# A change to a kernel

A Trainium2 kernel in Tile for eight cores. Each change is traced through the code before it is run; then its result is given, and at the end why.

## The inputs

From the reference program:

~~~python
kernel_name = 'mk_flamingo_gated_d2_seqx_r4_679b9d'
~~~

The reference program's inputs, by name, type and shape, before any split over the cores:

~~~text
x: bfloat16 [4, 1024, 256]
ctx_768: bfloat16 [4, 77, 192]
g_xattn: bfloat16 [2]
g_ffn: bfloat16 [2]
L0_xattn_Wq: bfloat16 [256, 256]
L0_xattn_bq: bfloat16 [256]
L0_xattn_Wk: bfloat16 [192, 256]
L0_xattn_bk: bfloat16 [256]
L0_xattn_Wv: bfloat16 [192, 256]
L0_xattn_bv: bfloat16 [256]
L0_xattn_Wo: bfloat16 [256, 256]
L0_xattn_bo: bfloat16 [256]
L0_ffn_Wg: bfloat16 [256, 8]
L0_ffn_W1: bfloat16 [8, 256, 1024]
L0_ffn_b1: bfloat16 [8, 1024]
L0_ffn_W2: bfloat16 [8, 1024, 256]
L0_ffn_b2: bfloat16 [8, 256]
L1_xattn_w_q: bfloat16 [256, 1024]
L1_xattn_w_kv: bfloat16 [192, 2048]
L1_xattn_w_out: bfloat16 [1024, 256]
L1_xattn_b_out: bfloat16 [256]
L1_ffn_W_in: bfloat16 [256, 1024]
L1_ffn_b_in: bfloat16 [1024]
L1_ffn_W_out: bfloat16 [1024, 256]
L1_ffn_b_out: bfloat16 [256]
~~~

## The kernel

This version passes the check below. Parts that the changes do not touch are left out, as marked.

~~~python
import contextlib
import concourse.bass as bass
import concourse.tile as tile
from concourse import mybir
from concourse.libnrt import get_dma_mask_from_physical, logical_to_physical_core_id
from concourse.kernels.custom_comms.mesh import tile_mesh_allgather_device
BF = mybir.dt.bfloat16
F32 = mybir.dt.float32
F16 = mybir.dt.float16
I32 = mybir.dt.int32
I16 = mybir.dt.int16
I8 = mybir.dt.int8
U32 = mybir.dt.uint32
ACT = mybir.ActivationFunctionType
ALU = mybir.AluOpType
AX = mybir.AxisListType
ET = mybir.EngineType
GROUPS = [list(range(8))]
KV = 77
SAFE = 128
def input_shard_spec():
    return {
        "x": (("core_a", "core_b"), "hbm", None),
        "ctx_768": (("core_a", "core_b"), None, None),
    }
def kernel(tc, ins, outs):
    nc = tc.nc
    out = outs[0]
    with (
        tc.sbuf_pool(name="const", bufs=1) as cp,
        tc.sbuf_pool(name="work", bufs=1) as wp,
        tc.sbuf_pool(name="rot", bufs=2) as rp,
        tc.psum_pool(name="psA", bufs=2) as pa,
        tc.psum_pool(name="psB", bufs=3) as pb,
        tc.psum_pool(name="psC", bufs=1) as pc,
    ):
        _body(tc, nc, ins, out, cp, wp, rp, pa, pb, pc)
def _body(tc, nc, ins, out, cp, wp, rp, pa, pb, pc):
    ins = {k: v[:] for k, v in ins.items()}
    V, S, G, T = nc.vector, nc.scalar, nc.gpsimd, nc.tensor
    def psA(dtype=F32, shape=None, name="psA"):
        return pa.tile(shape or [128, 2, 512], dtype, name=name, tag="A")
    def psB(dtype=F32, shape=None, name="psB"):
        return pb.tile(shape or [128, 512], dtype, name=name, tag="B")
    def psC(dtype=F32, shape=None, name="psC"):
        return pc.tile(shape or [128, 512], dtype, name=name, tag="C")
    def bg(n=4000):
        return tc.high_priority(offset=-n)
    def ct(shape, dtype, name):
        return cp.tile(shape, dtype, name=name)
    x_sb = ct([128, 4, 256], BF, "x_sb")
    nc.sync.dma_start(out=x_sb[:], in_=ins["x"][0].rearrange("(p c) d -> p c d", c=4))
    ctx_sb = ct([KV, 192], BF, "ctx_sb")
    nc.scalar.dma_start(out=ctx_sb[:], in_=ins["ctx_768"][0])
    def wload(name, k, n, eng=nc.sync, nm=None, cols=None, tag=None):
        src = ins[name]
        p = src.shape[0] // k
        t = cp.tile([p, k, n], BF, name=nm or name, tag=tag or nm or name)
        s = src if cols is None else src[:, cols[0]:cols[1]]
        eng.dma_start(out=t[:], in_=s.rearrange("(k p) n -> p k n", p=p))
        return t
    Wk0 = wload("L0_xattn_Wk", 2, 256, nc.scalar)
    Wq0 = wload("L0_xattn_Wq", 2, 256)
    bst0 = ct([8, 128], BF, "bst0")
    nc.scalar.dma_start(out=bst0[0:2, :], in_=ins["L0_xattn_bq"].rearrange("(m p) -> m p", p=128))
# ... lines 66 to 73 left out
    Wg = wload("L0_ffn_Wg", 2, 8)
    bb = ct([128, 3, 256], BF, "bb")
    for i, nm in enumerate(("L0_xattn_bo", "L1_xattn_b_out", "L1_ffn_b_out")):
        nc.sync.dma_start(out=bb[:, i, :], in_=ins[nm].unsqueeze(0).to_broadcast([128, 256]))
    Wq1 = wload("L1_xattn_w_q", 2, 1024)
    Wkv1 = wload("L1_xattn_w_kv", 2, 2048)
# ... lines 80 to 86 left out
    def load_experts(es):
        for e in es:
            if e % 2 == 0:
                load_experts.grp = cp.tile([128, 4, 2048], BF, name=f"mw{e}", tag=f"mw{e // 2}")
            grp = load_experts.grp
            w1 = grp[:, (e % 2) * 2, :].rearrange("p (k f) -> p k f", k=2)
            nc.sync.dma_start(out=w1, in_=ins["L0_ffn_W1"][e].rearrange("(k p) f -> p k f", p=128))
            w2 = grp[:, (e % 2) * 2 + 1, :].rearrange("p (k f) -> p k f", k=8)
            nc.sync.dma_start(out=w2, in_=ins["L0_ffn_W2"][e].rearrange("(k p) f -> p k f", p=128))
            W1.append(w1)
            W2.append(w2)
    load_experts(range(8))
    Wo1 = wload("L1_xattn_w_out", 8, 256, tag="L1_xattn_w_q")
    S.preload_act_table_set("natural_log_exp_and_others")
    ident = ct([128, 128], BF, "ident")
    G.memset(ident[:], 0.0)
    G.affine_select(out=ident[:], in_=ident[:], compare_op=ALU.not_equal, fill=1.0, base=0,
                    pattern=[[-1, 128]], channel_multiplier=1)
    ident16 = ct([128, 128], F16, "ident16")
# ... lines 106 to 128 left out
    MV = ct([128, 10, 16], BF, "MV")
# ... lines 130 to 134 left out
    U = ct([128, 128], BF, "U")
# ... lines 136 to 138 left out
    iota8 = ct([128, 8], F32, "iota8")
    G.iota(iota8[:], pattern=[[1, 8]], base=0, channel_multiplier=0, allow_small_or_imprecise_dtypes=True)
    iotas = ct([128, 256], F16, "iotas")
    G.iota(iotas[:], pattern=[[1, 256]], base=0, channel_multiplier=0, allow_small_or_imprecise_dtypes=True)
    identf = ct([128, 128], F32, "identf")
    G.tensor_copy(out=identf[:], in_=ident[:])
    zer = ct([128, 512], BF, "zer")
    V.memset(zer[:], 0.0)
    psw = psC()
    for i in range(9):
        T.matmul(psw[:], lhsT=zer[:, 0:128], rhs=zer[:], start=True, stop=True)
    def ln_tiles(nm):
        return (wp.tile([128, 4, 6], F32, name=nm + "st"), wp.tile([128, 4, 2], F32, name=nm + "mv"),
                wp.tile([128, 4], F32, name=nm + "rs"), wp.tile([128, 4], F32, name=nm + "nm"))
    def ln_stats(src, tiles, c):
        st, mv = tiles[0:2]
        V.bn_stats(out=st[:, c, :], in_=src[:, c, :])
        V.bn_aggr(out=mv[:, c, :], in_=st[:, c, :])
    ln_last = [None]
    def ln_rs(tiles, lo, hi):
        st, mv, rs, nm = tiles
        S.activation(rs[:, lo:hi], mv[:, lo:hi, 1], ACT.Ln, bias=eps[:])
        ln_last[0] = S.activation(rs[:, lo:hi], rs[:, lo:hi], ACT.Exp, scale=-0.5)
        V.scalar_tensor_tensor(out=nm[:, lo:hi], in0=mv[:, lo:hi, 0], scalar=-1.0, in1=rs[:, lo:hi],
                               op0=ALU.mult, op1=ALU.mult)
    def ln_apply(src, dst, tiles, c, eng):
        st, mv, rs, nm = tiles
        if eng == "v":
            return V.tensor_scalar(out=dst[:, c, :], in0=src[:, c, :], scalar1=mv[:, c, 0:1], scalar2=rs[:, c:c + 1],
                            op0=ALU.subtract, op1=ALU.mult)
        else:
            S.activation(dst[:, c, :], src[:, c, :], ACT.Identity, bias=nm[:, c:c + 1], scale=rs[:, c:c + 1])
    def groups(ns):
        out = []
        for i, n in enumerate(ns):
            if out and out[-1][2] == n:
                out[-1] = (out[-1][0], i + 1, n)
            else:
                out.append((i, i + 1, n))
        return out
    def cpy(eng, out, in_):
        if eng == "s":
            return S.copy(out=out, in_=in_)
        return V.tensor_copy(out=out, in_=in_)
    def transpose_half(dst, src, h, eng, bias=None, after=None):
        f16 = src.dtype == F16
        ps = psB(F16 if f16 else BF, [128, 2, 512])
        for c in range(2):
            for k in range(2):
                t = T.transpose(ps[:, k, c * 128:(c + 1) * 128], src[:, 2 * h + c, k * 128:(k + 1) * 128],
                            ident16[:] if f16 else ident[:])
        if bias is None:
            with tc.issue_after(after.ins) if after else contextlib.nullcontext():
                return t, cpy(eng, dst[:, :, h * 256:(h + 1) * 256], ps[:, :, 0:256])
        else:
# ... lines 194 to 196 left out
    def regs(engines, src, mn, mxv):
        why = "sums of at most 512 tokens of this core"
        _, vals = nc.values_load_multi_w_load_instructions(
            src, engines=engines, min_val=mn, max_val=mxv, skip_runtime_bounds_check_because=why)
        return vals
    def warm(n, t):
        ps = psC()
        for i in range(n):
            with tc.issue_after(t.ins):
                t = T.matmul(ps[:], lhsT=zer[:, 0:128], rhs=zer[:], start=True, stop=True)
        return t
    def flag(rec, nm, n=64):
        ok = wp.tile([128, n], BF, name=nm + "ok")
        r2 = rec.rearrange("p c h -> p (c h)")
        V.tensor_scalar(out=ok[:], in0=r2, scalar1=1e-30, scalar2=None, op0=ALU.is_ge)
        V.scalar_tensor_tensor(out=ok[:], in0=r2, scalar=1e25, in1=ok[:], op0=ALU.is_le, op1=ALU.mult)
        ps = psB()
        T.matmul(ps[0:1, 0:n], lhsT=ones[:, 0:1], rhs=ok[:], start=True, stop=True)
        fl = wp.tile([1, 1], I32, name=nm + "fl")
        V.tensor_reduce(out=fl[:], in_=ps[0:1, 0:n], axis=AX.X, op=ALU.min)
        return fl
    def unsafe(fl):
        return regs([ET.PE, ET.Activation, ET.DVE], fl[0:1, 0:1], 0, 128)[0] < SAFE
    def softmax_rows(sf, halves):
        n = 16 // halves
        m = wp.tile([128, 16], F32, name="gmax")
        for i in range(halves):
            o = i * 1280 // halves
            sv = sf[:, o:o + n * KV].rearrange("p (h c) -> p h c", c=KV)
            mv = m[:, i * n:(i + 1) * n]
            V.tensor_reduce(out=mv, in_=sv, axis=AX.X, op=ALU.max)
            V.tensor_tensor(out=sv, in0=sv, in1=mv.unsqueeze(2).to_broadcast([128, n, KV]), op=ALU.subtract)
            V.memset(sf[:, o + n * KV:o + 1280 // halves], 0.0)
        pb_ = wp.tile([128, 1280], BF, name="gp", tag="b8a")
        S.activation(pb_[:], sf[:], ACT.Exp)
        return pb_
    ctxT = ct([96, 2, KV], BF, "ctxT")
    psx = psB(BF, [128, 1024])
    for k in range(2):
        T.transpose(psx[0:96, k * 128:k * 128 + KV], ctx_sb[:, k * 96:(k + 1) * 96], ident[0:KV, 0:KV])
    S.copy(out=ctxT[:], in_=psx[0:96, 0:256].rearrange("p (k c) -> p k c", k=2)[:, :, 0:KV])
    V.tensor_copy(out=cpad[:, :, 256:256 + KV], in_=psx[0:96, 0:256].rearrange("p (k c) -> p k c", k=2)[:, :, 0:KV])
    psb = psB(BF, [128, 1024])
    T.transpose(psb[:, 0:8], bst0[:], ident[0:8, 0:8])
    bT0 = ct([128, 8], F32, "bT0")
    V.tensor_copy(out=bT0[:], in_=psb[:, 0:8])
    bqT, bkT, bvT = bT0[:, 0:2], bT0[:, 2:4], bT0[:, 6:8]
    ln0 = ln_tiles("ln0")
    xn0 = wp.tile([128, 4, 256], F16, name="xn0", tag="u1")
    xT0 = wp.tile([128, 2, 512], F16, name="xT0", tag="u2")
# ... lines 247 to 253 left out
    for m in range(2):
        ps = psB()
        for k in range(2):
            T.matmul(ps[:, 0:KV], lhsT=Wk0[:, k, m * 128:(m + 1) * 128], rhs=ctxT[:, k, :], start=k == 0, stop=k == 1)
        kT = rp.tile([128, KV], F16, name="kT0")
        V.tensor_scalar(out=kT[:], in0=ps[:, 0:KV], scalar1=bkT[:, m:m + 1], scalar2=None, op0=ALU.add)
        kb_last = G.tensor_tensor(out=kbd0[:, m, 0:616].rearrange("p (i c) -> p i c", c=KV),
                        in0=kT[:].unsqueeze(1).to_broadcast([128, 8, KV]),
                        in1=M0[:].unsqueeze(2).to_broadcast([128, 8, KV]), op=ALU.mult)
    qT0 = wp.tile([128, 2, 512], F16, name="qT0", tag="u3")
    for m in range(2):
        ps = psB()
        for k in range(2):
            T.matmul(ps[:], lhsT=Wq0[:, k, m * 128:(m + 1) * 128], rhs=xT0[:, k, :], start=k == 0, stop=k == 1)
        V.tensor_scalar(out=qT0[:, m, 0:256], in0=ps[:, 0:256], scalar1=bqT[:, m:m + 1], scalar2=None, op0=ALU.add)
        S.activation(qT0[:, m, 256:512], ps[:, 256:512], ACT.Identity, bias=bqT[:, m:m + 1])
    PT0 = wp.tile([128, 10, 512], BF, name="PT0", tag="pt")
    sc_mm = []
    for jj in range(5):
        ps = psA()
        for a in range(2):
            j = jj * 2 + a
            m, r = divmod(j, 5)
            sc0 = T.matmul(ps[:, a, :], lhsT=kbd0[:, m, r * 128:(r + 1) * 128], rhs=qT0[:, m, :], start=True, stop=True)
        sc_mm.append(sc0)
        S.activation(PT0[:, jj * 2:jj * 2 + 2, :], ps[:], ACT.Exp)
    hr0 = [(128 * j // KV, min(7, (128 * j + 127) // KV)) for j in range(5)]
    Vbd0 = ct([128, 10, 3, 17], F16, "Vbd0")
    for j in range(5):
# ... lines 283 to 285 left out
    for m in range(2):
        ps = psB()
        for j in range(5):
            h0, h1 = hr0[j]
            for h in range(h0, h1 + 1):
                o = 256 + 128 * j - KV * h
                for k in range(2):
                    with tc.issue_after(sc_mm[0].ins):
                        T.matmul(ps[:, j * 48 + (h - h0) * 16:j * 48 + (h - h0) * 16 + 16], lhsT=cpad[:, k, o:o + 128],
                                 rhs=Wv0[:, k, m * 128 + h * 16:m * 128 + h * 16 + 16], start=k == 0, stop=k == 1)
        pv = ps[:, 0:240].rearrange("p (j i d) -> p j i d", j=5, i=3)
        for lo, hi, n in groups([h1 - h0 + 1 for h0, h1 in hr0]):
            cpy("v", Vbd0[:, m * 5 + lo:m * 5 + hi, 0:n, 0:16], pv[:, lo:hi, 0:n, :])
    tg = ct([128, 4], F32, "tg")
    psg = psC()
    T.matmul(psg[:, 0:4], lhsT=ones[0:1, :], rhs=gr[:], start=True, stop=True)
    S.activation(tg[:], psg[:, 0:4], ACT.Exp, scale=2.0)
    V.tensor_scalar(out=tg[:], in0=tg[:], scalar1=1.0, scalar2=None, op0=ALU.add)
    V.reciprocal(tg[:], tg[:])
    V.tensor_scalar(out=tg[:], in0=tg[:], scalar1=-2.0, scalar2=1.0, op0=ALU.mult, op1=ALU.add)
    xTr = wp.tile([128, 2, 512], BF, name="xTr", tag="u5")
    for k in range(2):
        ps = psC(BF, [128, 1024])
        for c in range(4):
            T.transpose(ps[:, c * 128:(c + 1) * 128], x_sb[:, c, k * 128:(k + 1) * 128], ident[:])
        cpy("v", xTr[:, k, :], ps[:, 0:512])
    ps = psC()
    for k in range(2):
        T.matmul(ps[:, 0:8], lhsT=ones[:], rhs=Wg[:, k, :], start=k == 0, stop=k == 1)
    wgf = ct([128, 2, 8], F32, "wgf")
    wgs = ct([128, 2, 2, 8], BF, "wgs")
    V.scalar_tensor_tensor(out=wgf[:], in0=ps[:, 0:8].unsqueeze(1).to_broadcast([128, 2, 8]), scalar=-1.0 / 256.0,
                           in1=Wg[:], op0=ALU.mult, op1=ALU.add)
    V.tensor_copy(out=wgs[:, :, 0, :], in_=wgf[:])
    V.tensor_tensor(out=wgs[:, :, 1, :], in0=wgf[:], in1=wgs[:, :, 0, :], op=ALU.subtract)
    boB = ct([128, 2, 128], BF, "boB")
    V.tensor_copy(out=boB[:], in_=bT0[:, 4:6].unsqueeze(2).to_broadcast([128, 2, 128]))
    woT = ct([128, 2, 256], BF, "woT")
    ps = psC(BF, [128, 1024])
    for k in range(2):
        for m in range(2):
            T.transpose(ps[:, k * 256 + m * 128:k * 256 + (m + 1) * 128], Wo0[:, m, k * 128:(k + 1) * 128], ident[:])
    cpy("v", woT[:], ps[:, 0:512].rearrange("p (k n) -> p k n", k=2))
    ps = psC()
# ... lines 330 to 337 left out
    V.tensor_scalar(out=wwf[:], in0=ps[:, 0:16].rearrange("p (m e) -> p m e", m=2), scalar1=tg[:, 0:1], scalar2=None,
                    op0=ALU.mult)
    V.tensor_copy(out=wws[:, :, 0, :], in_=wwf[:])
    V.tensor_tensor(out=wws[:, :, 1, :], in0=wwf[:], in1=wws[:, :, 0, :], op=ALU.subtract)
    blog = ct([128, 8], F32, "blog")
    V.tensor_scalar(out=blog[:], in0=ps[:, 16:24], scalar1=tg[:, 0:1], scalar2=None, op0=ALU.mult)
# ... lines 344 to 350 left out
    on0 = wp.tile([128, 4, 256], F16, name="on0", tag="u4")
    oT0 = wp.tile([128, 2, 512], F16, name="oT0", tag="u6")
    x1 = wp.tile([128, 4, 256], F32, name="x1", tag="f1")
    wos0 = wp.tile([128, 2, 256], F16, name="wos0")
    with tc.issue_after(kb_last.ins):
        G.tensor_scalar(out=wos0[:], in0=Wo0[:], scalar1=tg[:, 0:1], scalar2=None, op0=ALU.mult)
    xh1 = wp.tile([128, 4, 256], BF, name="xh1")
    ln1 = ln_tiles("ln1")
    xTs = wp.tile([128, 2, 1280], BF, name="xTs")
    G.memset(xTs[:, :, 1024:1280], 0.0)
    rec0 = wp.tile([128, 4, 16], F32, name="rec0")
    def pv0(c):
        ps = psB()
# ... lines 364 to 372 left out
        V.tensor_tensor(out=on0[:, c, :].rearrange("p (h d) -> p h d", d=16), in0=pv[:, :, 0:16],
                        in1=rec.unsqueeze(2).to_broadcast([128, 16, 16]), op=ALU.mult)
# ... lines 375 to 384 left out
    wqT = cp.tile([128, 8, 256], BF, name="wqT", tag="wqT")
    for hf in range(2):
        ps = psB(BF, [128, 4, 256])
# ... lines 388 to 390 left out
        V.tensor_copy(out=wqT[:, hf * 4:(hf + 1) * 4, :], in_=ps[:])
    kT1 = wp.tile([128, 8, KV], BF, name="kT1")
    for hf in range(2):
        ps = psB(F32, [128, 4, 128])
# ... lines 395 to 398 left out
        V.tensor_copy(out=kT1[:, hf * 4:(hf + 1) * 4, :], in_=ps[:, :, 0:KV])
    QK = ct([128, 2, 1280], BF, "QK")
# ... lines 401 to 411 left out
    lg = wp.tile([128, 4, 8], F32, name="lg")
    mx = wp.tile([128, 4, 8], F32, name="mx")
    ix = wp.tile([128, 4, 8], U32, name="ix")
    ixf = wp.tile([128, 4, 2], F32, name="ixf")
    oh = wp.tile([128, 2, 4, 2, 8], BF, name="oh")
    sel = wp.tile([128, 2, 4, 8], BF, name="sel")
    sp = wp.tile([128, 4, 2, 8], F32, name="sp")
    sl = wp.tile([128, 4, 2], F32, name="sl")
    tots = wp.tile([128, 2, 4, 8], F32, name="tots")
    w_last, x_last = [None], [None]
    def wo0(c):
        ps = x1p[:, c, :]
        for k in range(2):
            t = T.matmul(ps, lhsT=oT0[:, k, c * 128:(c + 1) * 128], rhs=wos0[:, k, :], start=False, stop=k == 1,
                         skip_group_check=True)
        return t
    fl0 = []
    gt = wp.tile([128, 4, 2], F32, name="gt")
    oif = wp.tile([128, 8, 8], F32, name="oif")
    V.memset(oif[:, :, 4], 0.0)
    oi = wp.tile([128, 72], I32, name="oi")
    cntf = wp.tile([128, 8], F32, name="cntf")
    Pm = wp.tile([128, 4, 256], BF, name="Pm", tag="u1")
    A0 = wp.tile([128, 4, 2, 256], BF, name="A0")
    def attend(flagged):
        for c in range(4):
            pv0(c)
            if flagged and c == 3:
                fl0.append(flag(rec0[:], "f0"))
            if c % 2:
                transpose_half(oT0, on0, c // 2, None, bvT)
    attend(True)
    with tc.If(unsafe(fl0[0])):
        for c in range(4):
            sf = wp.tile([128, 1280], F32, name="gs", tag="b8c")
            for m in range(2):
                for a in range(2):
                    ps = psB()
                    T.matmul(ps[:, 0:308], lhsT=qT0[:, m, c * 128:(c + 1) * 128], rhs=kbd0[:, m, a * 308:(a + 1) * 308],
                             start=True, stop=True)
                    V.tensor_scalar(out=sf[:, m * 640 + a * 308:m * 640 + (a + 1) * 308], in0=ps[:, 0:308],
                                    scalar1=1e4, scalar2=-1e4, op0=ALU.min, op1=ALU.max)
            pb_ = softmax_rows(sf, 2)
            for m in range(2):
                ps = psB(BF, [128, 1024])
                for j in range(5):
                    T.transpose(ps[:, j * 128:(j + 1) * 128], pb_[:, (m * 5 + j) * 128:(m * 5 + j + 1) * 128], ident[:])
                V.tensor_copy(out=PT0[:, m * 5:m * 5 + 5, c * 128:(c + 1) * 128],
                              in_=ps[:, 0:640].rearrange("p (j t) -> p j t", j=5))
        attend(False)
    Vbd1 = ct([128, 10, 3, 64], BF, "Vbd1")
    hr = []
    for j in range(10):
        hr.append((128 * j // KV, min(15, (128 * j + 127) // KV)))
    def values1(j0, n, eng, after=None):
        ps = psA(F32, [128, 4, 256]) if n == 4 else psB(F32, [128, 2, 256])
        for j in range(j0, j0 + n):
            h0, h1 = hr[j]
            for h in range(h0, h1 + 1):
                o = 256 + 128 * j - KV * h
                for k in range(2):
                    with tc.issue_after(w_last[0].ins):
                        t = T.matmul(ps[:, j - j0, (h - h0) * 64:(h - h0 + 1) * 64], lhsT=cpad[:, k, o:o + 128],
                                     rhs=Wkv1[:, k, 1024 + h * 64:1024 + (h + 1) * 64], start=k == 0, stop=k == 1)
        w_last[0] = t
        def store(after):
            for lo, hi, m in groups([hr[j][1] - hr[j][0] + 1 for j in range(j0, j0 + n)]):
                with tc.issue_after(after.ins) if after else contextlib.nullcontext():
                    cpy(eng, Vbd1[:, j0 + lo:j0 + hi, 0:m, :], ps[:, lo:hi, 0:m * 64].rearrange("p j (i d) -> p j i d", d=64))
        return store
    def route():
        for c in range(4):
            for k in range(2):
                for i in range(2):
                    T.matmul(psl[:, c * 8:c * 8 + 8], lhsT=oT0[:, k, c * 128:(c + 1) * 128], rhs=wws[:, k, i, :],
                             start=False, stop=c + k + i == 5, skip_group_check=True)
        for c in range(4):
            w_last[0] = wo0(c)
        values1(0, 4, "s")(None)
        V.tensor_tensor(out=lg[:], in0=psl[:, 0:32].rearrange("p (c e) -> p c e", e=8),
                        in1=blog[:].unsqueeze(1).to_broadcast([128, 4, 8]), op=ALU.add)
# ... lines 493 to 496 left out
        V.tensor_copy(out=ixf[:], in_=ix[:, :, 0:2])
# ... lines 498 to 500 left out
        sl_ = V.tensor_tensor(out=sel[:], in0=oh[:, :, :, 0, :], in1=oh[:, :, :, 1, :], op=ALU.add)
        psp = psB()
        T.matmul(psp[:, 0:32], lhsT=U[:], rhs=sel[:, 0].rearrange("p c e -> p (c e)"), start=True, stop=False)
        T.matmul(psp[:, 0:32], lhsT=ones[:], rhs=sel[:, 1].rearrange("p c e -> p (c e)"), start=False, stop=True)
        w_last[0] = T.matmul(psp[:, 32:96], lhsT=ones[:], rhs=sel[:].rearrange("p i c e -> p (i c e)"), start=True, stop=True)
        for c in range(4):
            with tc.issue_after(sl_.ins):
                ln_stats(x1p, ln1, c)
            if c % 2:
                ln_rs(ln1, c - 1, c + 1)
        V.tensor_tensor(out=sp[:], in0=oh[:, 0], in1=psp[:, 0:32].rearrange("p (c e) -> p c e", e=8).unsqueeze(2)
                        .to_broadcast([128, 4, 2, 8]), op=ALU.mult)
        V.tensor_reduce(out=sl[:], in_=sp[:], axis=AX.X, op=ALU.add)
        S.copy(out=tots[:], in_=psp[:, 32:96].rearrange("p (i c e) -> p i c e", i=2, c=4))
        values1(4, 2, "s")(ln_last[0])
        w_last[0] = warm(4, w_last[0])
        for c in range(4):
            for i in range(2):
                V.tensor_scalar(out=A0[:, c, i, :], in0=iotas[:], scalar1=sl[:, c, i:i + 1], scalar2=None, op0=ALU.is_equal)
            x_last[0] = S.activation(xh1[:, c, :], x1p[:, c, :], ACT.Identity, bias=ln1[3][:, c:c + 1], scale=ln1[2][:, c:c + 1])
        V.tensor_tensor(out=gt[:], in0=mx[:, :, 0:2], in1=ln1[2][:].unsqueeze(2).to_broadcast([128, 4, 2]), op=ALU.mult)
        S.activation(gt[:], gt[:], ACT.Exp, scale=-1.0)
        G.tensor_copy(out=oif[:, :, 0:4], in_=tots[:, 1].rearrange("p c e -> p e c"))
# ... lines 524 to 528 left out
        for c in range(4):
            G.tensor_tensor(out=Pm[:, c, :], in0=A0[:, c, 0, :], in1=A0[:, c, 1, :], op=ALU.add)
    psb = psC(BF, [128, 1024])
    T.transpose(psb[:, 0:88], bst[:], ident[0:88, 0:88])
    bT = ct([128, 88], F32, "bT")
    V.tensor_copy(out=bT[:], in_=psb[:, 0:88])
    route()
    gcp = []
    for c in range(4):
        ps = psB(F32, [128, 2, 256]) if c < 3 else psC(F32, [128, 2, 256])
        for d in range(2):
            for i in range(2):
                with tc.issue_after(w_last[0].ins):
                    g_mm = T.matmul(ps[:, d, :], lhsT=xh1[:, c, d * 128:(d + 1) * 128], rhs=A0[:, c, i, :], start=i == 0,
                                    stop=i == 1)
        gcp.append(cpy("vsvs"[c], xTs[:, :, c * 256:(c + 1) * 256], ps[:]))
    w_last[0] = g_mm
    v1out = values1(6, 4, "v")
    with tc.issue_after(gcp[3].ins):
        tld = S.preload_act_table_set("gelu_apprx_tanh_and_others")
    cnt_pe = regs([ET.PE], oi[0:1, 64:72], 1, 512)
    cnt_act = regs([ET.Activation], oi[0:1, 64:72], 1, 512)
    cnt_v = regs([ET.DVE], oi[0:1, 64:72], 1, 512)
    yTs = wp.tile([128, 2, 1664], BF, name="yTs", tag="pt")
    yTe = [wp.tile([128, 2, 512 + 128], BF, name=f"yTe{i}", tag=f"y{i}") for i in range(2)]
    xes = [cp.tile([128, 2, 512 + 128], BF, name=f"xe{i}", tag=("kbd0", "Vbd0", "xe2")[i]) for i in range(3)]
    for t in yTe:
        G.memset(t[:], 0.0)
    gs = wp.tile([128, 8], F32, name="gs8")
    last_xcp0 = [None]
    def gates():
        with tc.issue_after(last_xcp0[0].ins):
            V.tensor_scalar(out=gt[:], in0=gt[:], scalar1=1.0, scalar2=None, op0=ALU.add)
        V.reciprocal(gt[:], gt[:])
        gb = wp.tile([128, 4, 2], BF, name="gb")
        V.tensor_copy(out=gb[:], in_=gt[:])
        ps = psC()
        for c in range(4):
            for j in range(2):
                for i in range(2):
                    T.matmul(ps[:, c * 2 + j:c * 2 + j + 1], lhsT=A0[:, c, i, j * 128:(j + 1) * 128], rhs=gb[:, c, i:i + 1],
                             start=i == 0, stop=i == 1)
        V.tensor_scalar(out=gs[:], in0=ps[:, 0:8], scalar1=tg[:, 2:3], scalar2=None, op0=ALU.mult)
    hTs = {}
    cm_last = [None]
    y_last, pe_last = [None], [None]
    def begin(e):
# ... lines 576 to 583 left out
        if e == 0:
            last_xcp0[0] = xcp
            v1out(xcp)
            for h in range(2):
                with tc.issue_after(xcp.ins):
                    cpy("v", x1[:, 2 * h:2 * h + 2, :], x1p[:, 2 * h:2 * h + 2, :])
        hT = wp.tile([128, 8, 512], BF, name="hTe", tag="b8c" if e % 2 == 0 else "b8a")
        return dict(e=e, sp=sp_, sa=sa_, sv=sv_, xe=xe, hT=hT)
    def ffn1(st, f):
        e = st["e"]
        ps = psB()
        for k in range(2):
            pe_last[0] = T.matmul(ps[:].shape_from_register(st["sp"]), lhsT=W1[e][:, k, f * 128:(f + 1) * 128],
                     rhs=st["xe"][:, k, 0:512].shape_from_register(st["sp"]), start=k == 0, stop=k == 1)
        return S.activation(st["hT"][:, f, :].shape_from_register(st["sa"]), ps[:].shape_from_register(st["sa"]),
                            ACT.Gelu_apprx_tanh, bias=b1T[:, e * 8 + f:e * 8 + f + 1])
    def ffn2(st, f):
        e = st["e"]
        if f == 0:
            st["ps"] = psA()
        for d in range(2):
            cm_last[0] = T.matmul(st["ps"][:, d, :].shape_from_register(st["sp"]), lhsT=W2[e][:, f, d * 128:(d + 1) * 128],
                     rhs=st["hT"][:, f, :].shape_from_register(st["sp"]), start=f == 0, stop=f == 7)
    def finish(st):
        e, ps = st["e"], st["ps"]
        off = regs([ET.DVE], oi[0:1, e * 8:e * 8 + 8], 0, 384)
        ye = yTe[e % 2]
        for d in range(2):
            V.tensor_scalar(out=ye[:, d, 0:512].shape_from_register(st["sv"]),
                            in0=ps[:, d, :].shape_from_register(st["sv"]),
                            scalar1=b2T[:, e * 2 + d:e * 2 + d + 1], scalar2=None, op0=ALU.add)
        for c in range(4):
            y_last[0] = V.tensor_copy(out=yTs[:, :, bass.ds(off[c] + c * 384, 128)], in_=ye[:, :, bass.ds(off[4 + c], 128)])
    b1T, b2T, binT = bT[:, 0:64], bT[:, 64:80], bT[:, 80:88]
    def scale_tiles(nm):
        return ct([128, 8], F32, nm + "sc"), ct([128, 8], F32, nm + "iv")
    def scales(sc, iv):
        V.tensor_scalar(out=iv, in0=iv, scalar1=1e-8, scalar2=None, op0=ALU.max)
        V.reciprocal(sc, iv)
        V.tensor_scalar(out=sc, in0=sc, scalar1=127.0, scalar2=None, op0=ALU.mult)
        V.tensor_scalar(out=iv, in0=iv, scalar1=1.0 / 127.0, scalar2=None, op0=ALU.mult)
    wos, woi = scale_tiles("wo")
    wis, wii = scale_tiles("wi")
    wiq8 = ct([128, 8, 256], I8, "wiq8")
    wi_ps = [None]
    def wi_part(i):
        hf = i // 2
        if i % 2 == 0:
            ps = wi_ps[0] = psC(BF, [128, 4, 256])
            for f in range(4):
                for k in range(2):
                    T.transpose(ps[:, f, k * 128:(k + 1) * 128], Win[:, k, (hf * 4 + f) * 128:(hf * 4 + f + 1) * 128], ident[:])
            for f in range(4):
                V.tensor_reduce(out=wii[:, hf * 4 + f:hf * 4 + f + 1], in_=ps[:, f, :], axis=AX.X, op=ALU.max,
                                apply_absolute_value=True)
            scales(wis[:, hf * 4:hf * 4 + 4], wii[:, hf * 4:hf * 4 + 4])
        else:
            ps = wi_ps[0]
            for f in range(4):
                V.tensor_scalar(out=wiq8[:, hf * 4 + f, :], in0=ps[:, f, :], scalar1=wis[:, hf * 4 + f:hf * 4 + f + 1],
                                scalar2=None, op0=ALU.mult)
    def wo_part(hf):
        fs = slice(hf * 4, (hf + 1) * 4)
        for f in range(hf * 4, hf * 4 + 4):
            with tc.issue_after(y_last[0].ins):
                V.tensor_reduce(out=woi[:, f:f + 1], in_=Wout[:, f, :], axis=AX.X, op=ALU.max, apply_absolute_value=True)
        scales(wos[:, fs], woi[:, fs])
    wiq = cp.tile([128, 8, 256], BF, name="wiq", tag="wqT")
# ... lines 652 to 654 left out
    PgT = wp.tile([128, 4, 2, 128], BF, name="PgT", tag="u3")
    def aside(e):
        if e in (0, 1, 3, 4):
            wi_part((0, 1, 0, 2, 3)[e])
        if e in (6, 7):
            c0 = (e - 6) * 2
            ps = psC(BF, [128, 4, 256])
            for c in (c0, c0 + 1):
                for j in range(2):
                    T.transpose(ps[:, c - c0, j * 128:(j + 1) * 128], Pm[:, c, j * 128:(j + 1) * 128], ident[:])
            for c in (c0, c0 + 1):
                for j in range(2):
                    V.tensor_scalar(out=PgT[:, c, j, :], in0=ps[:, c - c0, j * 128:(j + 1) * 128],
                                    scalar1=gs[:, c * 2 + j:c * 2 + j + 1], scalar2=None, op0=ALU.mult)
        if e == 7:
            with tc.issue_after(last_xcp[0].ins):
                for c in range(4):
                    G.tensor_copy(out=x1h[:, c, :], in_=x1[:, c, :])
                    g = G.tensor_tensor(out=x1l[:, c, :], in0=x1[:, c, :], in1=x1h[:, c, :], op=ALU.subtract)
            g_last[0] = g
            with tc.issue_after(g.ins):
                for hf in range(2):
                    g_last[0] = G.tensor_copy(out=wiq[:, hf * 4:(hf + 1) * 4, :], in_=wiq8[:, hf * 4:(hf + 1) * 4, :])
    x1h = wp.tile([128, 4, 256], BF, name="x1h", tag="u5")
    x1l = wp.tile([128, 4, 256], BF, name="x1l", tag="u6")
# ... lines 680 to 692 left out
        aside(e)
        prev = cur
    x2 = x1
    xn2 = wp.tile([128, 4, 256], BF, name="xn2", tag="u1")
    xT2 = wp.tile([128, 2, 512], BF, name="xT2", tag="u2")
    ln2 = ln_tiles("ln2")
    oT1 = cp.tile([128, 4, 8, 128], BF, name="oT1", tag="mw1")
    on1 = cp.tile([128, 4, 1024], BF, name="on1", tag="mw3")
    x3 = wp.tile([128, 4, 256], F32, name="x3", tag="xTs")
    rec1 = wp.tile([128, 4, 16], F32, name="rec1")
    xn3 = wp.tile([128, 4, 256], BF, name="xn3", tag="u4")
    xT3 = wp.tile([128, 2, 512], BF, name="xT3", tag="u6")
    ln3 = ln_tiles("ln3")
    am4 = wp.tile([128, 4], F32, name="am4")
    with tc.issue_after(last_gelu.ins):
        S.preload_act_table_set("natural_log_exp_and_others")
    def combine(c):
        ps = psB(BF, [128, 2, 512])
        for j in range(2):
            for d in range(2):
                T.transpose(ps[:, j, d * 128:(d + 1) * 128],
                            yTs[:, d, c * 384 + j * 128:c * 384 + (j + 1) * 128], ident[:])
        ys = rp.tile([128, 2, 256], BF, name="ys")
        cpy("svsv"[c], ys[:], ps[:, :, 0:256])
        return ys
    def combine2(c, ys):
        po = x2p[:, c, :]
        T.matmul(po, lhsT=ident[:], rhs=x1h[:, c, :], start=True, stop=False)
        T.matmul(po, lhsT=ident[:], rhs=x1l[:, c, :], start=False, stop=False)
        for j in range(2):
            cm_last[0] = T.matmul(po, lhsT=PgT[:, c, j, :], rhs=ys[:, j, :], start=False, stop=j == 1)
        ln_stats(x2p, ln2, c)
    PT1s = {}
    def scores1(c):
        PT1 = rp.tile([128, 10, 128], BF, name="PT1")
        ps = psA(F32, [128, 8, 128])
        ps2 = psB()
        for j in range(10):
            o = ps[:, j, :] if j < 8 else ps2[:, (j - 8) * 128:(j - 7) * 128]
            for k in range(2):
                T.matmul(o, lhsT=QK[:, k, j * 128:(j + 1) * 128], rhs=xT2[:, k, c * 128:(c + 1) * 128],
                         start=k == 0, stop=k == 1)
        S.activation(PT1[:, 0:8, :], ps[:], ACT.Exp, scale=0.125)
        S.activation(PT1[:, 8:10, :], ps2[:, 0:256].rearrange("p (j t) -> p j t", j=2), ACT.Exp, scale=0.125)
        PT1s[c] = PT1
    def pv1(c, pool=psC):
        pv1_norm(c, *pv1_mm(c, pool))
    def pv1_mm(c, pool):
        PT1 = PT1s[c]
        ps = psA()
        pd = pool()
        parts = []
        for j in range(10):
            h0, h1 = hr[j]
            for b in range(2):
                lo, hi = max(h0, 8 * b), min(h1, 8 * b + 7)
                if lo <= hi:
                    parts.append((j, b, lo, hi, h0))
        for b in range(2):
            pp = [p for p in parts if p[1] == b]
            for i, (j, _, lo, hi, h0) in enumerate(pp):
                T.matmul(ps[:, b, (lo - 8 * b) * 64:(hi + 1 - 8 * b) * 64], lhsT=PT1[:, j, :],
                         rhs=Vbd1[:, j, lo - h0:hi + 1 - h0, :].rearrange("p i d -> p (i d)"),
                         start=i == 0, stop=i == len(pp) - 1, skip_group_check=True)
        for j in range(10):
            h0, h1 = hr[j]
            T.matmul(pd[:, h0:h1 + 1], lhsT=PT1[:, j, :], rhs=MV[:, j, h0:h1 + 1],
                     start=j == 0, stop=j == 9, skip_group_check=True)
        return ps, pd
    def pv1_norm(c, ps, pd):
        rec = rec1[:, c, :]
        V.reciprocal(rec, pd[:, 0:16])
        for b in range(2):
            V.tensor_tensor(out=on1[:, c, b * 512:(b + 1) * 512].rearrange("p (h d) -> p h d", d=64),
                            in0=ps[:, b, :].rearrange("p (h d) -> p h d", d=64),
                            in1=rec[:, b * 8:(b + 1) * 8].unsqueeze(2).to_broadcast([128, 8, 64]), op=ALU.mult)
    def tr1(c):
        pt = psB(BF, [128, 1024])
        for m in range(8):
            T.transpose(pt[:, m * 128:(m + 1) * 128], on1[:, c, m * 128:(m + 1) * 128], ident[:])
        for b in range(2):
            S.copy(out=oT1[:, c, b * 4:(b + 1) * 4, :], in_=pt[:, b * 512:(b + 1) * 512].rearrange("p (m t) -> p m t", m=4))
    def wo1(c):
        po = psB()
        T.matmul(po[:, 0:256], lhsT=ident[:], rhs=bb[:, 1, :], start=True, stop=False)
        for m in range(8):
            T.matmul(po[:, 0:256], lhsT=oT1[:, c, m, :], rhs=Wo1[:, m, :], start=False, stop=m == 7)
        V.scalar_tensor_tensor(out=x3[:, c, :], in0=po[:, 0:256], scalar=tg[:, 1:2], in1=x2[:, c, :],
                               op0=ALU.mult, op1=ALU.add)
        ln_stats(x3, ln3, c)
        ln_rs(ln3, c, c + 1)
        ln_apply(x3, xn3, ln3, c, "svsv"[c])
        V.tensor_reduce(out=am4[:, c:c + 1], in_=xn3[:, c, :], axis=AX.X, op=ALU.max, apply_absolute_value=True)
    warm(4, cm_last[0])
    x2p = psA(F32, [128, 4, 256])
    ysl = [combine(0), combine(1), combine(2)]
    combine2(0, ysl[0])
    combine2(1, ysl[1])
    ysl.append(combine(3))
    ln_rs(ln2, 0, 2)
    combine2(2, ysl[2])
    warm(2, cm_last[0])
    combine2(3, ysl[3])
    warm(2, cm_last[0])
    for h in range(2):
        if h:
            ln_rs(ln2, 2, 4)
        for c in (2 * h, 2 * h + 1):
            y_last[0] = ln_apply(x2p, xn2, ln2, c, "sv"[c % 2])
        transpose_half(xT2, xn2, h, "vs"[h])
    for h in range(2):
        S.copy(out=x2[:, 2 * h:2 * h + 2, :], in_=x2p[:, 2 * h:2 * h + 2, :])
    ps = psA(BF, [128, 2, 1024])
    for k in range(2):
        for f in range(8):
            with tc.issue_after(cm_last[0].ins):
                T.transpose(ps[:, k, f * 128:(f + 1) * 128], wiq[:, f, k * 128:(k + 1) * 128], ident[:])
        S.copy(out=WinQ[:, k, :], in_=ps[:, k, :])
    every = cp.tile([128, 4, 7 * 256], BF, name="every", tag="mw0")
    pair = every[:, 2:4, :].rearrange("p a n -> p (a n)").rearrange("p (r c d) -> p r c d", r=7, c=2)
    parts = [every[:, c, :].rearrange("p (r d) -> p r d", r=7) for c in range(2)] + [pair[:, :, c, :] for c in range(2)]
    for c in range(4):
        with tc.issue_after(g_last[0].ins):
            G.memset(every[:, c], 0.0)
    for hf in range(2):
        wo_part(hf)
    for f in range(8):
        G.tensor_tensor(out=woq8[:, f, :], in0=Wout[:, f, :], in1=wos[:, f:f + 1].to_broadcast([128, 256]), op=ALU.mult)
        G.tensor_tensor(out=woq[:, f, :], in0=woq8[:, f, :], in1=woi[:, f:f + 1].to_broadcast([128, 256]), op=ALU.mult)
    def attend1(cs):
        for c in cs:
            sf = wp.tile([128, 1280], F32, name="gs", tag="b8c")
            for lo, hi in ((0, 1024), (1024, 1232)):
                ps = psA()
                for a in range(lo, hi, 512):
                    n = min(512, hi - a)
                    for k in range(2):
                        T.matmul(ps[:, (a - lo) // 512, 0:n], lhsT=xT2[:, k, c * 128:(c + 1) * 128], rhs=QK[:, k, a:a + n],
                                 start=k == 0, stop=k == 1)
                V.tensor_scalar(out=sf[:, lo:hi], in0=ps[:].rearrange("p a n -> p (a n)")[:, 0:hi - lo], scalar1=0.125,
                                scalar2=None, op0=ALU.mult)
            pb_ = softmax_rows(sf, 1)
            ps = psA(BF, [128, 2048])
            for j in range(10):
                T.transpose(ps[:, j * 128:(j + 1) * 128], pb_[:, j * 128:(j + 1) * 128], ident[:])
            PT1 = rp.tile([128, 10, 128], BF, name="PT1")
            V.tensor_copy(out=PT1[:], in_=ps[:, 0:1280].rearrange("p (j t) -> p j t", j=10))
            PT1s[c] = PT1
            pv1(c, psB)
            tr1(c)
            wo1(c)
    scores1(0)
    scores1(1)
    pv1(0)
    scores1(2)
    tr1(0)
    pv1(1)
    wo1(0)
    scores1(3)
    tr1(1)
    pv1(2)
    wo1(1)
    tr1(2)
    fla = flag(rec1[:, 0:2], "fa", 32)
    pv3 = pv1_mm(3, psC)
    with tc.If(unsafe(fla), preferred_fallthrough_block=False):
        attend1((0, 1))
    pv1_norm(3, *pv3)
    wo1(2)
    tr1(3)
    fl1 = flag(rec1[:, 2:4], "f1", 32)
    wo1(3)
    def core_max(col, nm):
        ps = psB()
        t = T.transpose(ps[0:1, 0:128], col, identf[:])
        return t, V.tensor_reduce(out=mines[nm][:, 0:1], in_=ps[0:1, 0:128], axis=AX.X, op=ALU.max)
    amc = wp.tile([128, 1], F32, name="amc")
    def amax3():
        V.tensor_reduce(out=amc[:], in_=am4[:], axis=AX.X, op=ALU.max)
        transpose_half(xT3, xn3, 0, "s")
        core_max(amc[:], "cx")
        xl = transpose_half(xT3, xn3, 1, "s")[1]
        with tc.issue_after(xl.ins):
            S.preload_act_table_set("gelu_and_others")
    with tc.If(unsafe(fl1), preferred_fallthrough_block=False) as cond:
        attend1((2, 3))
        amax3()
    with cond.Else():
        amax3()
    def chip_send(nm):
        every = wp.tile([1, 8, 8], F32, name=nm + "every")
        tile_mesh_allgather_device(tc, every[:], mines[nm][:], "R p f -> S p R f", replica_groups=GROUPS)
        return every
    def chip_recv(every, nm, t=None, v=None, post=0):
        sc = wp.tile([1, 3], F32, name=nm + "gm")
        with tc.issue_after(v.ins) if v else contextlib.nullcontext():
            V.tensor_reduce(out=sc[:, 2:3], in_=every[:], axis=AX.XY, op=ALU.max)
        V.tensor_scalar(out=sc[:, 1:2], in0=sc[:, 2:3], scalar1=1e-8, scalar2=1.0 / 32767.0, op0=ALU.max, op1=ALU.mult)
        V.reciprocal(sc[:, 0:1], sc[:, 1:2])
        ps = psB()
        with tc.issue_after(t.ins) if t else contextlib.nullcontext():
            t = T.matmul(ps[:, 0:2], lhsT=onesf[:], rhs=sc[:, 0:2], start=True, stop=True)
        warm(post, t)
        am = wp.tile([128, 2], F32, name=nm + "am")
        V.tensor_copy(out=am[:], in_=ps[:, 0:2])
        return am[:, 0:1], am[:, 1:2]
    ex = chip_send("cx")
    sx, sxi = chip_recv(ex, "cx", post=3)
    xq16 = wp.tile([128, 2, 512], I16, name="xq16", tag="u3")
    xq = wp.tile([128, 2, 512], BF, name="xq", tag="u5")
    for k in range(2):
        V.tensor_scalar(out=xq16[:, k, :], in0=xT3[:, k, :], scalar1=sx[:], scalar2=None, op0=ALU.mult)
        V.tensor_copy(out=xq[:, k, :], in_=xq16[:, k, :])
    gsc = wp.tile([128, 8], F32, name="gsc")
    V.tensor_scalar(out=gsc[:], in0=wii[:], scalar1=sxi[:], scalar2=None, op0=ALU.mult)
    hh = cp.tile([128, 16, 512], BF, name="hh", tag="mw2")
    hid, hq = hh[:, 0:8, :], hh[:, 8:16, :]
    hm = wp.tile([128, 8], F32, name="hm")
    for f in range(8):
        ps = psB()
        for k in range(2):
            tl = T.matmul(ps[:], lhsT=WinQ[:, k, f * 128:(f + 1) * 128], rhs=xq[:, k, :], start=k == 0, stop=k == 1)
        S.activation(hid[:, f, :], ps[:], ACT.Gelu, bias=binT[:, f:f + 1], scale=gsc[:, f:f + 1])
        V.tensor_reduce(out=hm[:, f:f + 1], in_=hid[:, f, :], axis=AX.X, op=ALU.max, apply_absolute_value=True)
    hmc = wp.tile([128, 1], F32, name="hmc")
    V.tensor_reduce(out=hmc[:], in_=hm[:], axis=AX.X, op=ALU.max)
    warm(4, tl)
    t0, v0 = core_max(hmc[:], "ch")
    eh = chip_send("ch")
    sh, shi = chip_recv(eh, "ch", warm(12, t0), v0, post=4)
    x3b = x3
    for c in range(4):
        G.tensor_tensor(out=x3b[:, c, :], in0=x3[:, c, :], in1=tgb[:, 2, :], op=ALU.add)
    tgh = wp.tile([128, 1], F32, name="tgh")
    V.tensor_tensor(out=tgh[:], in0=tg[:, 3:4], in1=shi[:], op=ALU.mult)
    hq16 = wp.tile([128, 8, 512], I16, name="hq16", tag="b8c")
    for c in range(4):
        ck = slice(c * 128, (c + 1) * 128)
        V.tensor_scalar(out=hq16[:, :, ck], in0=hid[:, :, ck], scalar1=sh[:], scalar2=None, op0=ALU.mult)
        cpy("vsvs"[c], hq[:, :, ck], hq16[:, :, ck])
    ov = out[:].rearrange("b s d -> (b s) d").rearrange("(r p c) d -> p r c d", r=8, c=4)
    fin = wp.tile([128, 4, 256], BF, name="fin", tag="u4")
    for c in range(4):
        ps = psB()
        for f in range(8):
            T.matmul(ps[:, 0:256], lhsT=hq[:, f, c * 128:(c + 1) * 128], rhs=woq[:, f, :], start=f == 0, stop=f == 7)
        V.scalar_tensor_tensor(out=fin[:, c, :], in0=ps[:, 0:256], scalar=tgh[:], in1=x3b[:, c, :],
                               op0=ALU.mult, op1=ALU.add)
        nc.scalar.dma_start(out=ov[:, 0, c, :], in_=fin[:, c, :])
    with tc.collective(replica_groups=GROUPS, shared_outs=[every[:]], sems=4) as cc:
        for arm in tc.SwitchCoreId([ET.Pool], n=128):
            base = arm.logical - arm.logical % 8
# ... lines 945 to 962 left out
~~~

## The check

Each version is built for the chip and then run in the instruction-level simulator with its race detector on. The run must end, and the outputs must be finite and agree with the reference within bounds. A version can fail by a data race, a semaphore race, a deadlock, NaN or inf, wrong values, a read of memory that it has not written, or a refusal by the build. The simulator fills memory that was never written with NaN and refuses most reads of bytes that still belong to an earlier tile. Tile gives a tile its slot at its first write; tiles of one tag take their slots in the order in which the code first writes them, while other ready work may be reordered; a deadlock over slots is found when the kernel is built.

## Change 1, to the kernel above

~~~diff
--- before.py
+++ after.py
@@ -819,7 +819,7 @@
     for f in range(8):
         G.tensor_tensor(out=woq8[:, f, :], in0=Wout[:, f, :], in1=wos[:, f:f + 1].to_broadcast([128, 256]), op=ALU.mult)
         G.tensor_tensor(out=woq[:, f, :], in0=woq8[:, f, :], in1=woi[:, f:f + 1].to_broadcast([128, 256]), op=ALU.mult)
-    def attend1(cs):
+    def attend1(cs, out):
         for c in cs:
             sf = wp.tile([128, 1280], F32, name="gs", tag="b8c")
             for lo, hi in ((0, 1024), (1024, 1232)):
@@ -835,12 +835,13 @@
             ps = psA(BF, [128, 2048])
             for j in range(10):
                 T.transpose(ps[:, j * 128:(j + 1) * 128], pb_[:, j * 128:(j + 1) * 128], ident[:])
-            PT1 = rp.tile([128, 10, 128], BF, name="PT1")
+            PT1 = wp.tile([128, 10, 128], BF, name="PT1f")
             V.tensor_copy(out=PT1[:], in_=ps[:, 0:1280].rearrange("p (j t) -> p j t", j=10))
             PT1s[c] = PT1
             pv1(c, psB)
             tr1(c)
-            wo1(c)
+            if c in out:
+                wo1(c)
     scores1(0)
     scores1(1)
     pv1(0)
@@ -849,15 +850,17 @@
     pv1(1)
     wo1(0)
     scores1(3)
+    fla = flag(rec1[:, 0:2], "fa", 32)
     tr1(1)
-    pv1(2)
+    pv2 = pv1_mm(2, psC)
+    with tc.If(unsafe(fla), preferred_fallthrough_block=False):
+        attend1((0, 1), (0,))
+        V.memset(rec1[:, 2, :], 0.0)
+        V.tensor_copy(out=PT1s[3][:], in_=PT1s[3][:])
+    pv1_norm(2, *pv2)
     wo1(1)
     tr1(2)
-    fla = flag(rec1[:, 0:2], "fa", 32)
-    pv3 = pv1_mm(3, psC)
-    with tc.If(unsafe(fla), preferred_fallthrough_block=False):
-        attend1((0, 1))
-    pv1_norm(3, *pv3)
+    pv1(3)
     wo1(2)
     tr1(3)
     fl1 = flag(rec1[:, 2:4], "f1", 32)
@@ -875,7 +878,7 @@
         with tc.issue_after(xl.ins):
             S.preload_act_table_set("gelu_and_others")
     with tc.If(unsafe(fl1), preferred_fallthrough_block=False) as cond:
-        attend1((2, 3))
+        attend1((2, 3), (2, 3))
         amax3()
     with cond.Else():
         amax3()
~~~

### Trace

1. Hunks in order.
 - `attend1(cs, out)`: a new Python parameter, a tuple.
 - `PT1 = wp.tile([128, 10, 128], BF, name="PT1f")`: the fallback weights leave pool `rot` (tag PT1, two slots) for a new one-slot tag in `work`.
 - `if c in out: wo1(c)`: the output projection in the fallback becomes conditional.
 - The main sequence: `fla` moves to just after `scores1(3)`; `pv1(2)` is split into `pv1_mm(2, psC)` and `pv1_norm(2, *pv2)`; the If moves between them. The If gains a memset of `rec1[:, 2, :]` and a self-copy of `PT1s[3]`. `pv1(3)` becomes whole again.
 - `attend1((2, 3), (2, 3))` in the second If.

2. Parameter `out`. Does hiding the outer `out` (the DRAM output) hurt? Inside `attend1` the name is only used in `if c in out`, and `wo1`, `tr1`, `pv1` have their own scopes. `ov = out[:]` is in `_body`, where `out` is unchanged.

3. Flag position. `flag(rec1[:, 0:2], "fa", 32)` reads columns 0 and 1. These are written by `V.reciprocal(rec, pd[:, 0:16])` in `pv1(0)` and `pv1(1)`, both earlier in the code. The view `p c h -> p (c h)` has 32 elements, which agrees with n=32. No never-written column enters. Its PSUM tile is psB, written by the matmul and read by the reduce at once.

4. The `PT1` rotation, two slots. Writes in order: c=0 slot 0, c=1 slot 1, c=2 after `pv1(0)` has read slot 0, c=3 after `pv1(1)` has read slot 1. At the If both c=2 (being read by `pv1_mm(2)`) and c=3 (not yet read) are live. Would a fallback tile under tag PT1 wait for a slot? A first one could take c=2's slot, the second c=0's slot once read, so it would even work; with `PT1f` it does not arise. c=3 keeps its slot until `pv1(3)`.

5. `PT1f` with one slot. First If: c=0 writes it by `V.tensor_copy`, `pv1(0, psB)` reads it with the numerator and `pd` matmuls; c=1 then needs the slot, and all its readers precede it in code. The second If repeats for c=2 and c=3. No reader of an older `PT1f` comes after a newer first write: `PT1s[0]` and `PT1s[1]` have no use after the If, and c=2, 3 are replaced before `pv1` in the second. No cycle.

6. PSUM A (two slots of two banks). Order: scores 0, scores 1, pv 0, scores 2, pv 1, scores 3, pv 2. At the If, pv 2's tile is held until `pv1_norm(2, *pv2)`; scores 3's slot is released by its `S.activation` read. Inside, each c takes four A tiles: two score chunks, the BF transposes, pv. Each is consumed before the next is written: score chunk to `sf`, transposes to `PT1f`, pv by `pv1_norm`. One free slot suffices, and Tile takes slots from a free pool. After the If, `pv1(3)` takes A again once a slot is free. Closed by the consuming line of each.

7. PSUM C and B. `pd` of pv 2 holds the only C slot through the If. Does the body ask for C? `attend1` calls `pv1(c, psB)`; `tr1` and `wo1` use psB. No. After the If, `pv1_norm(2)` reads `pd`, and only then does `pv1(3)`, with default `psC`, write the next. B has three slots and each tile there is consumed within its own helper.

8. Accumulation groups: can a fallback matmul's `start` clear the bits of pv 2's banks? Those groups have finished with `stop` and nothing accumulates there afterwards; distinct live tiles also have distinct banks. In `pv1_mm` the overlapped columns of `pd` accumulate with start only at j=0, as the bits over the bank demand.

9. Values when the branch is taken. `attend1((0, 1), (0,))` redoes softmax, `on1`, `oT1` for 0 and 1. `wo1(0)` ran before the If, so it must be redone: c=0 is in `(0,)`. It rebuilds `x3[:, 0, :]` from `po` and `x2[:, 0, :]`, a separate tile, so repeating adds nothing twice; stats, `xn3` and `am4[:, 0]` are overwritten. `wo1(1)` has not run yet; it follows the If and reads the new `oT1[:, 1]`. Both covered. For the second If, `wo1(2)` and `wo1(3)` both ran before, and `(2, 3)` redoes both.

10. The memset of `rec1[:, 2, :]`. Could zeros survive? `pv1_norm(2)` after the If runs `V.reciprocal` onto the same 16 columns, on the same engine, and Tile records the write-after-write. Then `on1[:, 2]` uses the fresh reciprocal, and `fl1` reads `rec1[:, 2:4]` later still, after `pv1(3)` has filled column 3. When the branch is skipped, the reciprocal writes it anyway. No value depends on the memset. It writes SBUF F32 on VectorE, which is legal.

11. The self-copy. `V.tensor_copy(out=PT1s[3][:], in_=PT1s[3][:])`: the entry for 3 is the tile of `scores1(3)`, since the first If only replaces keys 0 and 1. All ten rows were written by the two Exp activations (0:8 and 8:10). The Trainium skill warns of partly overlapping operands in the two-port modes, where one port overwrites what the other has yet to read. Here source and destination coincide exactly, so each port writes the elements it read itself; the bf16 values come out unchanged. The effect is an ordering edge: `pv1(3)` reads after it.

12. Engines of the If. `unsafe` loads the register on PE, Activation and DVE. The body uses T, S, V only: psum copies, Exp, memset, copies. No Pool instruction, so each engine in the body has its condition.

13. Space. `PT1f` adds 10*128*2 = 2560 bytes per partition. The const allocations are partly left out (`woq8`, `cpad`, tags), so the total cannot be formed; a remaining risk of a refusal for space.

14. Activation tables. The first If uses Exp, Ln, Identity and copies, all before the `gelu_and_others` preload in `amax3`. Its place relative to the preloads is unaltered.

15. Weighing. No fault was found. The riskiest new access is `PT1s[3]` held live over the If while the fallback needs a `PT1` of its own; the `PT1f` tag closes it. The `rec1` memset is closed by the reciprocal in `pv1_norm(2)`, and the missing `wo1(1)` by the call after the If. The forecast is a pass, with space the leftover doubt.

Verdict before the run: it passes the check (chance of passing: 82 in 100).

### Result

The version deadlocked.

~~~text
concourse.bass_interp.DeadlockException: Deadlock detected!
Tile psA_2431 (needed by I-2429, BassTileConditionalBlock from kernel.py::856) is waiting for a slot of tag 'A' of pool 'psA' (bufs=2); only 1 of that tag's slots is held (by psA_2401), but this control-flow block can't start until as many are free as its body uses.
If the tiles on a line above must be live at the same time, raise bufs= for their tag or give some of them another tag.
Core 0, ins I-2584, InstReciprocal from kernel.py::764 deadlocked waiting for instruction I-2582, InstMemset from kernel.py::858 to complete in instruction I-2584
Core 0, ins I-2585, InstTensorTensor from kernel.py::766 deadlocked waiting for instruction I-2584, InstReciprocal from kernel.py::764 to complete in instruction I-2585
Core 0, ins I-2586, InstTensorTensor from kernel.py::766 deadlocked waiting for instruction I-2584, InstReciprocal from kernel.py::764 to complete in instruction I-2586
Core 0, ins I-2586, InstTensorTensor from kernel.py::766 deadlocked waiting for instruction I-2585, InstTensorTensor from kernel.py::766 to start in instruction I-2586
Core 0, ins I-2588, InstMatmult from kernel.py::777 deadlocked waiting for instruction I-2572, InstMatmult from kernel.py::772 to start in instruction I-2588
Core 0, ins I-2589, InstMatmult from kernel.py::779 deadlocked waiting for instruction I-2580, InstTensorCopy from kernel.py::774 to complete in instruction I-2589
Core 0, ins I-2589, InstMatmult from kernel.py::779 deadlocked waiting for instruction I-2572, InstMatmult from kernel.py::772 to start in instruction I-2589
Core 0, ins I-2589, InstMatmult from kernel.py::779 deadlocked waiting for instruction I-2588, InstMatmult from kernel.py::777 to start in instruction I-2589
Core 0, ins I-2590, InstMatmult from kernel.py::779 deadlocked waiting for instruction I-2580, InstTensorCopy from kernel.py::774 to complete in instruction I-2590
Core 0, ins I-2590, InstMatmult from kernel.py::779 deadlocked waiting for inst
~~~

## Trying a fix

The If (856) needs slots of tag A for `psA_2431`; of two, only `psA_2401` is held, yet the block starts only when as many are free as its body uses, so both. The holder is the tile of `pv1_mm(2, psC)`, freed by the two multiplies I-2585 and I-2586 of `pv1_norm(2, *pv2)`. They wait for the reciprocal I-2584, which waits for the memset I-2582 of `rec1[:, 2, :]` (858) inside that If: a cycle. The text is cut after I-2590. Before the change, `pv1_norm(3, *pv3)` needed nothing from its If and could be scheduled ahead of it. The added memset sets off the cycle. A repair can free the norm from the block. Moving the norm ahead while keeping the memset would zero column 2 for `fl1`, so the memset goes.

~~~diff
--- before.py
+++ after.py
@@ -856,5 +856,4 @@
     with tc.If(unsafe(fla), preferred_fallthrough_block=False):
         attend1((0, 1), (0,))
-        V.memset(rec1[:, 2, :], 0.0)
         V.tensor_copy(out=PT1s[3][:], in_=PT1s[3][:])
     pv1_norm(2, *pv2)
~~~

Without the memset the body writes neither `rec1[:, 2]` nor `on1[:, 2]`, so `pv1_norm(2, *pv2)` can run first and free both its A and C tiles. The self-copy stays: it delays only `pv1(3)`, which holds no PSUM tile before the If. No count or byte is added, and no value depended on the memset. What remains is the 2560 bytes of `PT1f` and a possible second fault that the deadlock hid; both weigh little. Chance of passing: 88 in 100.

The patched version was refused by the build.

~~~text
(TensorTensor: I-2186)Source Kernel "test_kernel:timed_kernel"File "kernel.py",line 820 [ERROR] [NCC_EBIR028] Integer TensorTensor operation mult requires matching dtypes for all operands, got in0=bfloat16 in1=float32 out=int8 - All operands of an integer TensorTensor operation on Pool must have the same dtype. Shift operations are the exception where in1 (shift amount) must be uint32.
~~~

### A second try, on top of the first

The slot deadlock is gone; a refusal that it hid now shows. The message puts I-2186 at line 820, a TensorTensor mult on Pool with `in0=bfloat16 in1=float32 out=int8`. That is `G.tensor_tensor(out=woq8[:, f, :], in0=Wout[:, f, :], in1=wos[:, f:f + 1].to_broadcast([128, 256]), op=ALU.mult)`; here, with `out=int8`, an integer operand makes it an integer operation, whose dtypes must match. The line is the base's own, untouched by change 1 and by the first patch; the message does not say why the base was accepted. The next line reads the same int8 `woq8` with float32 `woi`, the same slip. A repair must scale by a per-partition value without an integer TensorTensor on Pool. `wiq8` is made so by `V.tensor_scalar`, so both lines take that form.

~~~diff
--- before.py
+++ after.py
@@ -818,6 +818,6 @@
         wo_part(hf)
     for f in range(8):
-        G.tensor_tensor(out=woq8[:, f, :], in0=Wout[:, f, :], in1=wos[:, f:f + 1].to_broadcast([128, 256]), op=ALU.mult)
-        G.tensor_tensor(out=woq[:, f, :], in0=woq8[:, f, :], in1=woi[:, f:f + 1].to_broadcast([128, 256]), op=ALU.mult)
+        V.tensor_scalar(out=woq8[:, f, :], in0=Wout[:, f, :], scalar1=wos[:, f:f + 1], scalar2=None, op0=ALU.mult)
+        V.tensor_scalar(out=woq[:, f, :], in0=woq8[:, f, :], scalar1=woi[:, f:f + 1], scalar2=None, op0=ALU.mult)
     def attend1(cs, out):
         for c in cs:
~~~

The products are the same, each a value times its partition's float32 scale, and the int8 form matches the `wiq8` line. No tile or byte is added, and first writes keep their code order. The risks are a different rounding to int8 on VectorE, a refusal of the int8 input, an integer Pool operation in lines left out, and an ordering fault that the build stop hid. None looks likely, but together they count. Chance of passing: 77 in 100.

The patched version passed the check.

The run confirms that the two patches together pass; the patched version was not run on a chip. Dropping the memset cures the cycle: with it gone the build got past the deadlock. It gives up that one line, on which no value depended. The move of both products from Pool to VectorE answers the refusal, but no run tested the `woq` line alone, so "the same slip" there is not proven. `woq8` and `woq` are set in lines left out: that `woq8` is int8 rests on the message, and the dtype of `woq` is not shown. That "an integer operand makes it an integer operation" is a reading: the refusal prints only a case with an int8 output.

## Why change 1 failed

The case is decided by the deadlock message's rule: a block "can't start until as many are free as its body uses". Before the change `pv3` also straddled its If. There the body wrote `rec1` and `on1` only for c=0 and 1, so `pv1_norm(3, *pv3)` depended on nothing in the block and could be scheduled first, freeing its slot.

The second fault has the rule that its refusal prints: an integer TensorTensor on Pool needs one dtype for all operands, shifts apart. The passing kernel has the same lines, so the runs do not show why only the once-patched version met it.

On a chip. The build stops while the instructions are being ordered, so no program exists and nothing reaches a chip.

The trace in hindsight. Step 6 went wrong with "One free slot suffices". It treated the body's A tiles as rotating one at a time, as straight-line code would. The count of four A tiles per trip was right, but was not set against two slots minus the one that `pv2` held.

Step 10 looked at the memset only for values. "Tile records the write-after-write" was the decisive edge, and it was not followed to the slot that `pv1_norm(2, *pv2)` has to free.

Step 4's remark that tag PT1 "would even work" was not run. Step 7 asked the right question for tag C, but not for tag A. Step 15's pass fell with these.

The refusal of the int8 product lay outside the trace, in lines that the change does not touch.

To carry over. When a tile stays live across a Tile If, count the slots of its tag that the body uses as needed all at once at entry. If the live tile leaves too few, check whether any access that must end before its slot is freed depends, directly or through other instructions and even by a write-after-write, on an instruction inside the block.
